# A change to a kernel

A Trainium2 kernel in Tile for eight cores. Each change is traced through the code before it is run; then its result is given, and at the end why.

## The inputs

From the reference program:

~~~python
kernel_name = 'mk_sandwich_d1_jaxref_r8_712bd5'
~~~

The reference program's inputs, by name, type and shape, before any split over the cores:

~~~text
L0_attn_feature: bfloat16 [4, 1024, 128]
L0_attn_wq_w: bfloat16 [128, 128]
L0_attn_wq_b: bfloat16 [128]
L0_attn_w2_w: bfloat16 [128]
L0_attn_w2_b: bfloat16 [1]
L0_attn_ln_g: bfloat16 [128]
L0_attn_ln_b: bfloat16 [128]
L0_ffn_Wq: bfloat16 [128, 128]
L0_ffn_bq: bfloat16 [128]
L0_ffn_Wk: bfloat16 [128, 128]
L0_ffn_bk: bfloat16 [128]
L0_ffn_Wv: bfloat16 [128, 128]
L0_ffn_bv: bfloat16 [128]
L0_ffn_Wo: bfloat16 [128, 128]
L0_ffn_bo: bfloat16 [128]
L0_ffn_Wg: bfloat16 [128, 8]
L0_ffn_bg: bfloat16 [8]
L0_ffn_W1: bfloat16 [8, 128, 512]
L0_ffn_b1: bfloat16 [8, 512]
L0_ffn_W2: bfloat16 [8, 512, 128]
L0_ffn_b2: bfloat16 [8, 128]
L0_ffn_g1: bfloat16 [128]
L0_ffn_be1: bfloat16 [128]
L0_ffn_g2: bfloat16 [128]
L0_ffn_be2: bfloat16 [128]
~~~

## The kernel

This version passes the check below. Parts that the changes do not touch are left out, as marked.

~~~python
import bisect
import itertools
import ml_dtypes
import numpy as np
from concourse import bass, mybir
F32 = mybir.dt.float32
BF = mybir.dt.bfloat16
AF = mybir.ActivationFunctionType
ALU = mybir.AluOpType
AX = mybir.AxisListType
EPS = 1e-5
LA = 26
NQ = 64 + LA
TOL = 0.03
DLO, DHI = 1e-25, 1e30
def input_shard_spec():
    return {"L0_attn_feature": (("core_a", "core_b"), None, None)}
def _bf(a):
    return np.ascontiguousarray(a).astype(ml_dtypes.bfloat16)
def _consts(nc):
    c = {}
    p = np.arange(128)[:, None]
# ... lines 23 to 51 left out
    cosT = np.tile(np.cos(emb).T, (16, 1))
    sinT = np.tile((np.sin(emb) * sgn).T, (16, 1))
# ... lines 54 to 59 left out
class Op:
    def __init__(self, alts, emit, deps=(), first=0.0):
        self.alts, self.emit, self.deps, self.first = alts, emit, list(deps), first
        self.eng = self.start = self.end = None
class Planner:
    MISC = ("vp", "vt", "g3", "g2", "g1", "g0", "sp")
    UNIT = ("g0", "g1", "g2", "sp")
    HOP = 185.0
    OWN = {"pe": 0.0, "act": 130.0, "dve": 130.0, "pool": 130.0}
    GAP = {"pe": 2.0, "act": 4.0, "dve": 4.0, "pool": 30.0}
    def __init__(self, banks):
        self.busy = {e: [] for e in self.OWN}
        self.ops = []
        self.banks = {b: (t, []) for b, t in banks.items()}
        self.held = {}
    def fit(self, eng, ready, cost):
        b = self.busy[eng]
        i = bisect.bisect_right(b, (ready, float("inf")))
        if i and b[i - 1][1] > ready:
            ready = b[i - 1][1]
        while i < len(b) and b[i][0] < ready + cost:
            ready = max(ready, b[i][1])
            i += 1
        return ready
    def put(self, o, lo=0.0):
        best = None
        for eng, cost in o.alts:
            r = max(lo, o.first)
            for d in o.deps:
                r = max(r, d.end + (self.OWN[eng] if d.eng == eng else self.HOP))
            c = cost + self.GAP[eng]
            st = self.fit(eng, r, c)
            if best is None or st + c < best[2]:
                best = (eng, st, st + c)
        o.eng, o.start, o.end = best
        bisect.insort(self.busy[o.eng], (o.start, o.end))
    def fixed(self, eng, start, cost, emit):
        o = Op([(eng, cost)], lambda e: emit())
        o.eng, o.start, o.end = eng, start, start + cost
        bisect.insort(self.busy[eng], (o.start, o.end))
        self.ops.append(o)
        return o
    def group(self, ops, bank=None, held=None, names=MISC, slack=60.0):
        lo = 0.0
        while True:
# ... lines 105 to 117 left out
            if bank:
                a, b = ops[bank[0]].start, ops[bank[1]].end + 185.0
                ends = []
                for name in names:
                    t, spans = self.banks[name]
                    c = [e for s_, e in spans if s_ < b and e > a]
                    if a >= t and not c:
                        got = name
                        break
                    ends.append(min(c) if a >= t else t)
                else:
                    nxt = min(ends)
            if nxt is None and held:
                name, i, j, lim = held
                a2, b2 = ops[i].start, ops[j].end
                c = sorted(e for s_, e in self.held.get(name, ()) if s_ < b2 and e > a2)
                if len(c) >= lim:
                    nxt = ops[0].start + max(20.0, c[len(c) - lim] - a2)
            if nxt is None:
                break
            for o in ops:
                self.busy[o.eng].remove((o.start, o.end))
            lo = max(nxt, ops[0].start + 20.0)
        if bank:
            self.banks[got][1].append((a, b))
            for o in ops:
                o.bank = got
        if held:
            self.held.setdefault(held[0], []).append((a2, b2))
        self.ops += ops
        return ops
    def fill_in(self, cost, emit, lo, hi):
        st = self.fit("pe", lo, cost)
        if st + cost > hi:
            return
        for name, (t, spans) in self.banks.items():
            if st >= t and not any(s_ < st + cost + 30 and e > st for s_, e in spans):
                spans.append((st, st + cost + 30))
                self.fixed("pe", st, cost, lambda: emit(name))
                return
    def emit(self):
        for o in sorted(self.ops, key=lambda o: o.start):
            o.emit(o.eng)
def kernel(tc, ins, outs):
    nc = tc.nc
    out = outs[0]
    C = _consts(nc)
    pid = nc.partition_id()
    half = pid % 2
    A = lambda k: ins["L0_attn_" + k]
    Fi = lambda k: ins["L0_ffn_" + k]
    V, G, S_, T_ = nc.vector, nc.gpsimd, nc.scalar, nc.tensor
    cp = tc.tile_pool(name="const", bufs=1)
    const = cp.__enter__()
    def ct(shape, dt, name):
        return const.tile(shape, dt, name=name)
# ... lines 174 to 187 left out
    W = {}
    for nm in ("Wq", "Wk", "Wv", "Wo"):
        W[nm] = ct([128, 128], BF, nm)
        nc.sync.dma_start(out=W[nm][:], in_=Fi(nm)[:, :])
    rows = ct([64, 128], BF, "rows")
    G.memset(rows[:], 0.0)
# ... lines 194 to 197 left out
    nc.sync.dma_start(out=rope[:], in_=C["rope"][:, :, :])
    bc = {}
    for nm, v in [("lng", A("ln_g")), ("lnb", A("ln_b")), ("bo", Fi("bo")), ("g1", Fi("g1")), ("be1", Fi("be1")),
                  ("g2", Fi("g2")), ("be2", Fi("be2"))]:
        t = ct([128, 128], BF, "bc_" + nm)
        nc.sync.dma_start(out=t[:], in_=v[:].partition_broadcast(128))
        bc[nm] = t
    bgb = ct([128, 8], BF, "bgb")
    nc.sync.dma_start(out=bgb[:], in_=Fi("bg")[:].partition_broadcast(128))
# ... lines 207 to 216 left out
    a = 64
    while a < 1024:
        s = 16 if a < 160 else 26
        seq.append((a, s))
        a += s
    NS = len(seq)
    UT = ct([128, 1024 + 128], BF, "UT")
    QT = ct([128, 1024 + 128], BF, "QT")
    KT = [ct([128, 129], BF, "KT%d" % i) for i in range(2)]
# ... lines 226 to 236 left out
    epst = ct([128, 1], F32, "epst")
    V.memset(epst[:], EPS)
    onesb = ct([128, 1], BF, "onesb")
    V.memset(onesb[:], 1.0)
# ... lines 241 to 255 left out
    uTo = ct([128, 4, 128], BF, "uTo")
    x2o = ct([128, 4, 128], F32, "x2o")
    uo = ct([128, 4, 128], BF, "uo")
    ropeo = ct([128, 2, 512], F32, "ropeo")
    x1 = ct([128, 4, 128], F32, "x1")
    x1T = ct([128, 512], BF, "x1T")
    x1Tf = ct([128, 512], F32, "x1Tf")
# ... lines 263 to 268 left out
    ubo = ct([128, 4, 128], F32, "ubo")
    comb = ct([128, 4, 8], F32, "comb")
    wgf = ct([128, 8], F32, "wgf")
    bgf = ct([128, 8], F32, "bgf")
    wk_cm = tc.tile_pool(name="work", bufs=1)
    work = wk_cm.__enter__()
    psA = tc.tile_pool(name="psA", bufs=1, space=bass.MemoryType.PSUM)
    pa = psA.__enter__()
# ... lines 277 to 279 left out
    def misc(shape, dt):
        return pa.tile(shape, dt, name="misc", tag="g%d" % next(turn), bufs=1)
    def rstd(dst, var):
        G.tensor_tensor(dst, var, nhalf[:, 0:var.shape[-1]], ALU.pow)
    def eps_(var, e=V):
        e.tensor_scalar(var, var, EPS, None, ALU.add)
    stx = work.tile([128, 8, 6], F32, name="stx")
    mvx = work.tile([128, 8, 2], F32, name="mvx")
    rsx = work.tile([128, 8], F32, name="rsx")
    fTt = [ct([128, 128], BF, "fTt%d" % i) for i in range(8)]
    V.tensor_copy(qf[:], colq[:])
    def f_norm(t):
        V.tensor_scalar(ftok[:, t, :], xt[:, t, :], mvx[:, t, 0:1], rsx[:, t:t + 1], ALU.subtract, ALU.mult)
    def f_stats(t):
        V.bn_stats(stx[:, t, :], xt[:, t, :])
        V.bn_aggr(mvx[:, t, :], stx[:, t, :])
        eps_(mvx[:, t, 1:2])
    f_stats(0)
    f_stats(1)
    rstd(rsx[:, 0:2], mvx[:, 0:2, 1])
    f_norm(0)
    f_norm(1)
    V.tensor_copy(KT[0][0:64, 0:128], ftok[0:64, 0, :])
    tps = []
    for t in range(2):
        tp = misc([128, 128], BF)
        T_.transpose(tp[:], ftok[:, t, :], ident)
        tps.append(tp)
    for t in range(2):
        S_.copy(fTt[t][:], tps[t][:])
    V.tensor_copy(UT[:, 0:64], tps[0][:, 0:64])
    for t in range(2):
# ... lines 312 to 315 left out
    TEND = NS * T0 + 1100.0
    P = Planner({"g0": 0.0, "g1": 0.0, "g2": 0.0, "g3": 0.0, "sp": TEND, "vt": TEND, "vp": TEND})
    def bank(name, shape, dt):
        return pa.tile(shape, dt, name="bk", tag=name, bufs=1)
    def alts(eng, cost):
        return list(zip(eng, cost)) if isinstance(eng, tuple) else [(eng, cost)]
    def op(eng, cost, emit, deps=(), first=0.0):
        f = emit if isinstance(eng, tuple) else (lambda e: emit())
        return P.group([Op(alts(eng, cost), f, deps, first)])[0]
    def pe_misc(cost, mk, deps, readers, first=0.0):
        box = {}
        ops = []
        def em(e):
            box["t"] = mk(lambda shape, dt: bank(ops[0].bank, shape, dt))
        ops.append(Op(alts("pe", cost), em, deps, first))
        for eng, c, fn in readers:
            ops.append(Op(alts(eng, c), (lambda e, fn=fn: fn(box["t"])), [ops[0]]))
        return P.group(ops, bank=(0, len(ops) - 1))[1:]
    def pe_copy(cost, mk, deps, dst, src=lambda t: t[:], first=0.0, c=(150, 158)):
        box = {}
        ops = []
        def em(e):
            box["t"] = mk(lambda shape, dt: bank(ops[0].bank, shape, dt))
        def cp_(e):
            (V.tensor_copy if e == "dve" else S_.copy)(dst, src(box["t"]))
        ops.append(Op(alts("pe", cost), em, deps, first))
        ops.append(Op([("dve", c[0]), ("act", c[1])], cp_, [ops[0]]))
        return P.group(ops, bank=(0, 1))[1]
    def setup():
        def mk(misc):
            t = misc([128, 64], BF)
            T_.transpose(t[:], rows[:], ident[0:64, 0:64])
            return t
        def rdr(t):
            V.tensor_copy(cols[:], t[:])
            V.tensor_copy(colb[:], cols[:])
        c_ = pe_misc(60, mk, [], [("dve", 250, rdr)])[-1]
        def mk2(misc):
            t = misc([128, 2], F32)
            T_.matmul(t[:], lhsT=perm, rhs=colb[:, 0:2], start=True, stop=True)
            return t
        b_ = pe_misc(60, mk2, [c_], [("dve", 70, lambda t: V.tensor_copy(bsw[:], t[:]))])[-1]
        h_ = None
        def swp():
            for nm in ("Wq", "Wk"):
                src = W[nm][:].rearrange("p (h s j) -> p h s j", h=16, s=2)
                G.tensor_copy(Wsw[nm][:, :, 0, :], src[:, :, 1, :])
                G.tensor_copy(Wsw[nm][:, :, 1, :], src[:, :, 0, :])
        s_ = op("pool", 700, swp)
        def ro():
            for j in range(2):
                G.tensor_copy(ropeo[:, j, :].rearrange("p (i c) -> p i c", i=4).unsqueeze(2),
                              rope[:, j, :].rearrange("p (i h c) -> p i h c", i=4, h=2)[:, :, H, :])
        r_ = op("pool", 1100, ro)
        op("pool", 250, lambda: G.tensor_copy(identf[:], ident))
        op("pool", 300, lambda: (G.tensor_copy(wgf[:], wg[:]), G.tensor_copy(bgf[:], bgb[:])))
        bvb = ct([128, 128], BF, "bvb")
        v_ = op("pool", 500, lambda: G.tensor_scalar(bvb[:], ident, 0.0, cols[:, 2:3], ALU.mult, ALU.add), [c_])
        def mk3(misc):
            t = misc([128, 128], F32)
            T_.matmul(t[:], lhsT=bvb[:], rhs=W["Wo"][:], start=True, stop=True)
            return t
        pe_misc(107, mk3, [v_], [("dve", 202, lambda t: V.tensor_tensor(bos[:], t[:], bc["bo"][:], ALU.add))])
        return c_, b_, h_, s_, r_
    H = bass.ds(half, 1)
    Wsw = {nm: ct([128, 16, 2, 4], BF, nm + "sw") for nm in ("Wq", "Wk")}
    def bn(src, st, mv, deps, first=0.0):
        d = op("dve", 202, lambda: V.bn_stats(st, src), deps, first)
        d = bn.mean = op("dve", 75, lambda: V.bn_aggr(mv, st), [d])
        return op(("dve", "pool"), (69, 120), lambda e: eps_(mv[:, 1:2], VG[e]), [d])
    def front(t):
        s_ = bn(xt[:, t, :], stx[:, t, :], mvx[:, t, :], [])
        p_ = op("pool", 505, lambda: rstd(rsx[:, t:t + 1], mvx[:, t, 1:2]), [s_])
        n_ = op("dve", 110, lambda: f_norm(t), [p_])
        def mk(misc):
            tp = misc([128, 128], BF)
            T_.transpose(tp[:], ftok[:, t, :], ident)
            return tp
        c_ = pe_copy(107, mk, [n_], fTt[t][:])
        def mk2(misc):
            qp = misc([128, 128], F32)
            T_.matmul(qp[:], lhsT=wq[:], rhs=fTt[t][:], start=True, stop=True)
            return qp
# ... lines 399 to 401 left out
    VG = {"dve": V, "pool": G}
    kdone, vdone, qmdone = {}, {}, {}
    x2done, utdone = {}, {}
    def stats(src, tag, dep):
        st = work.tile([128, 6], F32, name="st" + tag)
        mv = work.tile([128, 2], F32, name="mv" + tag)
        rs = work.tile([128, 1], F32, name="rs" + tag)
        a_ = bn(src, st[:], mv[:], dep)
        m_ = bn.mean
        return mv[:, 0:1], rs, m_, op("pool", 505, lambda: rstd(rs[:], mv[:, 1:2]), [a_])
    def ln_affine(src, dst, g, b, tag, dep):
        mu, rs, m_, r_ = stats(src, tag, dep)
        d = op("dve", 263, lambda: V.scalar_tensor_tensor(dst, src, mu, g, ALU.subtract, ALU.mult), [m_])
        return op("dve", 263, lambda: V.scalar_tensor_tensor(dst, dst, rs[:], b, ALU.mult, ALU.add), [d, r_])
    def post(t, first, setup_ops):
        c_, b_, h_, sw_, ro_ = setup_ops
        th = work.tile([128, 128], F32, name="th%d" % t)
        y = work.tile([128, 128], F32, name="y%d" % t)
        o1 = work.tile([128, 128], F32, name="o1%d" % t)
        def mk(misc):
            tp = misc([128, 128], BF)
            T_.transpose(tp[:], UT[:, t * 128:(t + 1) * 128], ident)
            return tp
        r = pe_misc(107, mk, [], [("act", 158, lambda tp: S_.activation(th[:], tp[:], AF.Tanh))], first=first)[-1]
        d = op("dve", 202, lambda: V.scalar_tensor_tensor(y[:], th[:], 1.0, ftok[:, t, :], ALU.add, ALU.mult), [r])
        d = ln_affine(y[:], o1[:], bc["lng"][:], bc["lnb"][:], "a%d" % t, [d])
        mu, rs, m_, r_ = stats(o1[:], "b%d" % t, [d])
        d = op("dve", 194, lambda: V.tensor_scalar(o1[:], o1[:], mu, None, ALU.subtract), [m_])
        d = op("dve", 263, lambda: V.scalar_tensor_tensor(x2[:, t, :], o1[:], rs[:], xt[:, t, :], ALU.mult, ALU.add), [d, r_])
        x2done[t] = d
        mu3, rs3, m_, d = stats(x2[:, t, :], "c%d" % t, [d])
        d = op("dve", 256, lambda: V.tensor_scalar(ut[:, t, :], x2[:, t, :], mu3, rs3[:], ALU.subtract, ALU.mult), [d])
        utdone[t] = d
        def mk2(misc):
            tp = misc([128, 128], BF)
            T_.transpose(tp[:], ut[:, t, :], ident)
            return tp
        ud = pe_copy(107, mk2, [d], uT[:, t * 128:(t + 1) * 128])
        sl = slice(t * 128, (t + 1) * 128)
        t1 = work.tile([128, 128], F32, name="t1%d" % t)
        t2 = work.tile([128, 128], F32, name="t2%d" % t)
        def mk3(misc):
            p = misc([128, 2, 128], F32)
            T_.matmul(p[:, 0, :], lhsT=W["Wk"][:], rhs=uT[:, sl], start=True, stop=True)
            T_.matmul(p[:, 1, :], lhsT=Wsw["Wk"][:].rearrange("p a b c -> p (a b c)"), rhs=uT[:, sl], start=True, stop=True)
            return p
        r = pe_misc(214, mk3, [ud, b_, sw_], [
            ("dve", 263, lambda p: V.scalar_tensor_tensor(t1[:], p[:, 0, :], cols[:, 1:2], rope[:, 0, sl], ALU.add, ALU.mult)),
            ("dve", 263, lambda p: V.scalar_tensor_tensor(t2[:], p[:, 1, :], bsw[:, 1:2], rope[:, 1, sl], ALU.add, ALU.mult))])
        kdone[t] = op(("dve", "pool"), (202, 409), lambda e: VG[e].tensor_tensor(kT[:, sl], t1[:], t2[:], ALU.add), r)
        def mk4(misc):
            p = misc([128, 128], F32)
            T_.matmul(p[:], lhsT=uT[:, sl], rhs=W["Wv"][:], start=True, stop=True)
            return p
        vdone[t] = pe_copy(107, mk4, [ud], Vaug[:, t, :, 0:8], lambda p: p[:].rearrange("p (h j) -> p h j", h=16), c=(202, 158))
        if t % 2 == 1:
# ... lines 458 to 461 left out
            q1 = work.tile([128, 128], F32, name="q1%d" % t)
            q2 = work.tile([128, 128], F32, name="q2%d" % t)
            qb = work.tile([128, 128], BF, name="qb%d" % t)
            def mk5(misc):
                p = misc([128, 2, 128], F32)
                T_.matmul(p[:, 0, :], lhsT=W["Wq"][:], rhs=uTo[:, i, :], start=True, stop=True)
                T_.matmul(p[:, 1, :], lhsT=Wsw["Wq"][:].rearrange("p a b c -> p (a b c)"), rhs=uTo[:, i, :], start=True, stop=True)
                return p
            r = pe_misc(214, mk5, [g_, ro_], [
                ("dve", 263, lambda p: V.scalar_tensor_tensor(q1[:], p[:, 0, :], cols[:, 0:1], ropeo[:, 0, osl], ALU.add, ALU.mult)),
                ("dve", 263, lambda p: V.scalar_tensor_tensor(q2[:], p[:, 1, :], bsw[:, 0:1], ropeo[:, 1, osl], ALU.add, ALU.mult))])
            d = op(("dve", "pool"), (202, 409), lambda e: VG[e].tensor_tensor(qb[:], q1[:], q2[:], ALU.add), r)
            ds_ = [op("dve", 335, lambda r4=r4: V.tensor_tensor(
                Qm[:, i, 4 * r4:4 * r4 + 4, :], qb[:].unsqueeze(1).to_broadcast([128, 4, 128]),
                dm[:, 4 * r4:4 * r4 + 4, :], ALU.mult), [d]) for r4 in range(4)]
            qmdone[i] = ds_
            def own():
                G.tensor_copy(x2o[:, i, :].unsqueeze(1), x2[:].rearrange("p (i h) c -> p i h c", i=4)[:, i, H, :])
                G.tensor_copy(uo[:, i, :].unsqueeze(1), ut[:].rearrange("p (i h) c -> p i h c", i=4)[:, i, H, :])
                G.tensor_add(ubo[:, i, :], uo[:, i, :], bos[:])
            op("pool", 850, own, [utdone[t], x2done[t]])
    NB = 15
    vdone_ = {}
    RES = [ct([128, 128], BF, "RES%d" % i) for i in range(NB)]
    OKT = [ct([128, 128], BF, "OKT%d" % i) for i in range(NB)]
    KC = [ct([128, 129], BF, "KC%d" % i) for i in range(NB)]
    EC = [ct([128, 128], BF, "EC%d" % i) for i in range(NB)]
# ... lines 489 to 492 left out
    def verify(j, first):
        a = 64 * (j + 1)
        kc, ec = KC[j], EC[j]
        rz = work.tile([128, 1], F32, name="rz%d" % j)
        res, ok = RES[j], OKT[j]
        free = [op("pool", 420, lambda: (G.memset(kc[:, 128:129], 1.0), G.tensor_copy(ec[:, 0:64], ident[:, 0:64])))]
        def mk(misc):
            tp = misc([128, 128], BF)
            T_.transpose(tp[:], UT[:, a - 64:a + 64], ident)
            return tp
        d1 = pe_misc(107, mk, free, [("dve", 131, lambda tp: V.tensor_copy(kc[:, 0:128], tp[:]))], first=first)[-1]
        def mk2(misc):
            p = misc([128, 64], F32)
            T_.matmul(p[:], lhsT=ident, rhs=maskc[:, 0:64], start=True, stop=False)
            T_.matmul(p[:], lhsT=UT[:, a - 64:a + 64], rhs=QT[:, a:a + 64], start=False, stop=True)
            return p
        d2 = pe_misc(107, mk2, free, [("act", 110, lambda p: S_.activation(ec[:, 64:128], p[:], AF.Exp))], first=first)[-1]
        def mk3(misc):
            p = misc([128, 129], F32)
            T_.matmul(p[:], lhsT=flag[:, 0:128], rhs=onehot, start=True, stop=False)
            T_.matmul(p[:], lhsT=ec[:], rhs=kc[:], start=False, stop=True)
            return p
        def rdr(p):
            V.reciprocal(rz[:], p[:, 128:129])
            V.scalar_tensor_tensor(res[:], p[:, 0:128], rz[:], kc[:, 0:128], ALU.mult, ALU.subtract)
        d3 = pe_misc(120, mk3, [d1, d2], [("dve", 470, rdr)])[-1]
        def count():
            V.tensor_scalar(ok[:], res[:], TOL, None, ALU.is_le)
            V.scalar_tensor_tensor(ok[:], res[:], -TOL, ok[:], ALU.is_ge, ALU.mult, accum_out=cnt[:, j:j + 1])
        vdone_[j] = op("dve", 520, count, [d3])
    st_ = dict(units=[], evac=None)
    SC = float(1.0 / np.sqrt(8.0))
    def job(i, kts, firstjob):
# ... lines 526 to 529 left out
        for x, (kt, r) in enumerate(order):
            ub_ = {}
            def s_em(e, kt=kt, r=r, ub_=ub_):
                ub_["s"] = bank(ub_["o"].bank, [128, 512], F32)
                T_.matmul(ub_["s"][:], lhsT=kT[:, kt * 128:(kt + 1) * 128],
                          rhs=Qm[:, i, 4 * r:4 * r + 4, :].rearrange("p h c -> p (h c)"), start=True, stop=True)
            so = Op([("pe", 225)], s_em, [kdone[kt], vdone[kt], qmdone[i][r]])
            ub_["o"] = so
            def e_em(e, ub_=ub_):
                ub_["e"] = work.tile([128, 512], BF, name="eu", tag="eu", bufs=16)
                S_.activation(ub_["e"][:], ub_["s"][:], AF.Exp, scale=SC)
            eo = Op([("act", 478)], e_em, [so])
            def av_em(e, kt=kt, r=r, ub_=ub_, x=x):
                if x == 0:
                    box["acc"] = pa.tile([128, 16, 9], F32, name="acc", tag="acc", bufs=1)
                for c in range(4):
                    h = 4 * r + c
                    T_.matmul(box["acc"][:, h, :], lhsT=ub_["e"][:, c * 128:(c + 1) * 128], rhs=Vaug[:, kt, h, :],
                              start=(x == 0 and c == 0), stop=(x >= n - 4), skip_group_check=True)
            deps = [eo]
            if x == 0 and st_["evac"] is not None:
                deps.append(st_["evac"])
            if lastav is not None:
                deps.append(lastav)
            lastav = Op([("pe", 110)], av_em, deps)
            P.group([so, eo, lastav], bank=(0, 1), held=("eu", 1, 2, 14), names=P.UNIT, slack=900.0)
        part = Oacc[:, i, :, :] if firstjob else work.tile([128, 16, 9], F32, name="part%d_%d" % (i, kts[0]))[:]
        def ev(e):
            (V.tensor_copy if e == "dve" else S_.copy)(part, box["acc"][:])
        st_["evac"] = op(("dve", "act"), (215, 172), ev, [lastav])
        if firstjob:
            odone[i] = st_["evac"]
        else:
            odone[i] = op(("dve", "pool"), (215, 440), lambda e: VG[e].tensor_tensor(
                Oacc[:, i, :, :], part, Oacc[:, i, :, :], ALU.add), [st_["evac"], odone[i]])
        return odone[i]
    odone = {}
    x1done = {}
    def after(i, dep):
        P.HOP = 650.0 if i < 3 else 200.0
        after_(i, dep)
        P.HOP = 185.0
    def after_(i, dep):
        rdn = work.tile([128, 16], F32, name="rdn%d" % i)
        on = work.tile([128, 16, 8], BF, name="on%d" % i)
        onT = work.tile([128, 128], BF, name="onT%d" % i)
        def nrm():
            V.reciprocal(rdn[:], Oacc[:, i, :, 8])
            V.tensor_tensor(on[:], Oacc[:, i, :, 0:8], rdn[:].unsqueeze(2).to_broadcast([128, 16, 8]), ALU.mult)
        d = op("dve", 450, nrm, [dep])
        def mk(misc):
            tp = misc([128, 128], BF)
            T_.transpose(tp[:], on[:].rearrange("p h j -> p (h j)"), ident)
            return tp
        d = pe_misc(107, mk, [d], [("dve", 131, lambda tp: V.tensor_copy(onT[:], tp[:]))])[-1]
        def mk2(misc):
            p = misc([128, 128], F32)
            T_.matmul(p[:], lhsT=onT[:], rhs=W["Wo"][:], start=True, stop=True)
            return p
        d = pe_misc(107, mk2, [d], [("dve", 202, lambda p: V.tensor_tensor(x1[:, i, :], p[:], ubo[:, i, :], ALU.add))])[-1]
        d = ln_affine(x1[:, i, :], x1[:, i, :], bc["g1"][:], bc["be1"][:], "d%d" % i, [d])
        def mk3(misc):
            p = misc([128, 128], F32)
            T_.transpose(p[:], x1[:, i, :], identf[:])
            return p
        sl = slice(i * 128, (i + 1) * 128)
        c1, x1done[i] = pe_misc(300, mk3, [d], [("dve", 202, lambda p: V.tensor_copy(x1T[:, sl], p[:])),
                                                ("dve", 202, lambda p: V.tensor_copy(x1Tf[:, sl], p[:]))])
        def den_ok():
            V.tensor_scalar(dok[i][:], Oacc[:, i, :, 8], DLO, None, ALU.is_ge)
            V.scalar_tensor_tensor(dok[i][:], Oacc[:, i, :, 8], DHI, dok[i][:], ALU.is_le, ALU.mult, accum_out=cnt[:, NB + i:NB + i + 1])
        cdone.append(op("dve", 300, den_ok, [dep]))
    cdone = []
    dok = [ct([128, 16], F32, "dok%d" % i) for i in range(4)]
    def verdict():
        d = op("dve", 89, lambda: V.tensor_reduce(good[:], cnt[:], AX.X, ALU.add), cdone + list(vdone_.values()))
        d = op("dve", 69, lambda: V.tensor_scalar(bad[:], good[:], NB * 128 + 64 - 0.5, None, ALU.is_lt), [d])
        def mk(misc):
            p = misc([1, 1], F32)
            T_.matmul(p[:], lhsT=bad[:], rhs=onesb[:], start=True, stop=True)
            return p
        pe_misc(110, mk, [d], [("dve", 65, lambda p: V.tensor_copy(badi[:], p[:]))])
    def settled(row):
        c_ = [k for k, (a_, s_) in enumerate(seq) if a_ >= row]
        return (c_[0] if c_ else NS) * T0 + 1050.0
    def plan():
        for t in (2, 3):
# ... lines 617 to 621 left out
        def jobs(i, kts):
            e = job(i, kts, not seen[i])
            seen[i] = True
            return e
# ... lines 626 to 635 left out
        P.HOP = 400.0
        for j in range(NB):
            verify(j, TEND + 10000.0 + 2300.0 * j)
        P.HOP = 185.0
        last_ = jobs(3, list(range(8)))
        after(3, last_)
        P.HOP = 230.0
        verdict()
    spb, vpb, vtb = {}, {}, {}
    def pre_s(k):
        spb[k] = bank("sp", [128, NQ], F32)
        T_.matmul(spb[k][:], lhsT=ident, rhs=maskc, start=True, stop=False)
    def chain_s(k):
        a_ = seq[k][0]
        T_.matmul(spb[k][:], lhsT=UT[:, a_ - 64:a_ + 64], rhs=QT[:, a_:a_ + NQ], start=False, stop=True)
    def pre_v(k):
        s_ = seq[k][1]
        vpb[k] = bank("vp", [128, 129], F32)
        T_.matmul(vpb[k][:], lhsT=flag[:, s_:s_ + 128], rhs=onehot, start=True, stop=False)
    def sweep_exp(k):
        S_.activation(Eb[k % 2][:, 64:], spb[k][:], AF.Exp, scale=rd[:, k:k + 1])
    def sweep_v(k):
        s_ = seq[k][1]
        E, K = Eb[k % 2], KT[k % 2]
        vtb[k] = bank("vt", [128, LA + NQ], F32)
        T_.matmul(vtb[k][:], lhsT=K[:, 0:128], rhs=E[:, 64 - LA:], start=True, stop=True)
        T_.matmul(vpb[k][:], lhsT=E[:, s_:s_ + 128], rhs=K[:], start=False, stop=True)
    def sweep_u(k):
        a_ = seq[k][0]
        V.tensor_copy(UT[:, a_ - LA:a_ + NQ], vtb[k][:])
        V.reciprocal(rd[:, k + 1:k + 2], vpb[k][:, 128:129])
    def sweep_k(k):
        V.tensor_scalar(KT[(k + 1) % 2][:, 0:128], vpb[k][:, 0:128], rd[:, k + 1:k + 2], None, ALU.mult)
    def edge_v():
        vtb[NS] = bank("vt", [128, LA + NQ], F32)
        p0 = 64 + 1024 - (seq[-1][0] + seq[-1][1])
        T_.matmul(vtb[NS][:, 0:LA], lhsT=KT[NS % 2][:, 0:128], rhs=ident[:, p0 - LA:p0], start=True, stop=True)
    def edge_u():
        V.tensor_copy(UT[:, 1024 - LA:1024], vtb[NS][:, 0:LA])
    pre_s(0)
    chain_s(0)
    pre_v(0)
    for k in range(NS):
        t = k * T0
        P.fixed("act", t, 222, lambda k=k: sweep_exp(k))
        P.fixed("pe", t + 388, 110, lambda k=k: sweep_v(k))
        P.fixed("dve", t + 632, 262, lambda k=k: sweep_u(k))
        P.fixed("dve", t + 1008, 262, lambda k=k: sweep_k(k))
        if k + 1 < NS:
            P.fixed("pe", t + 510, 40, lambda k=k: pre_s(k + 1))
            P.fixed("pe", t + 985, 42, lambda k=k: chain_s(k + 1))
            P.fixed("pe", t + T0 + 205, 60, lambda k=k: pre_v(k + 1))
    P.fixed("pe", NS * T0 + 190, 40, edge_v)
    P.fixed("dve", NS * T0 + 430, 60, edge_u)
    plan()
    def warm(n):
        P.fill_in(n / 2.4 + 6, lambda b: T_.matmul(bank(b, [128, 512], F32)[:, 0:n], lhsT=ident, rhs=blob[:, 0:n], start=True, stop=True), lo, hi)
    for k in range(NS):
        for n, lo, hi in ((512, k * T0 + 1030, (k + 1) * T0 + 200), (256, k * T0 + 555, k * T0 + 985)):
            warm(n)
    for t in range(2, 8):
        assert fdone[t].end < T0 * min([k for k, (a_, s_) in enumerate(seq) if a_ + NQ > 128 * t and a_ + 64 >= 128 * t])
    P.emit()
    ms_cm.__exit__(None, None, None)
    psA.__exit__(None, None, None)
    wk_cm.__exit__(None, None, None)
    badv = nc.values_load(badi[0:1, 0:1], min_val=0, max_val=128)
    with tc.If(badv > 0, preferred_fallthrough_block=False):
        psF = tc.tile_pool(name="psF", bufs=1, space=bass.MemoryType.PSUM)
        pf = psF.__enter__()
        wkf = tc.tile_pool(name="workf", bufs=1)
        wf = wkf.__enter__()
        ds = bass.ds
        def ft(name, shape, dt=F32):
            return wf.tile(shape, dt, name="f_" + name)
        def fp(shape, dt=F32):
            return pf.tile(shape, dt, name="fp", tag="fp", bufs=1)
        q1c, win, vcol = ft("q1c", [128, 1], BF), ft("win", [128, 64], BF), ft("vcol", [128, 1])
        prod, er, mr, onesr = ft("prod", [128, 64]), ft("er", [1, 65]), ft("mr", [1, 2]), ft("onesr", [1, 128])
        V.memset(onesr[:], 1.0)
        V.tensor_copy(UT[:, 0:64], fTt[0][:, 0:64])
        with tc.For_i(64, 1024, 1) as row:
            V.tensor_copy(q1c[:], QT[:, ds(row, 1)])
            V.tensor_copy(win[:], UT[:, ds(row - 64, 64)])
            p = fp([1, 64])
            T_.matmul(p[:], lhsT=q1c[:], rhs=win[:], start=True, stop=True)
            V.memset(er[:, 64:65], 0.0)
            V.tensor_copy(er[:, 0:64], p[:])
            V.tensor_reduce(mr[:, 0:1], er[:], AX.X, ALU.max, negate=True)
            S_.activation(er[:], er[:], AF.Exp, bias=mr[:, 0:1])
            V.tensor_reduce(mr[:, 1:2], er[:], AX.X, ALU.add)
            V.reciprocal(mr[:, 1:2], mr[:, 1:2])
            V.tensor_scalar(er[:], er[:], mr[:, 1:2], None, ALU.mult)
            pb = fp([128, 64])
            T_.matmul(pb[:], lhsT=onesr[:], rhs=er[:, 0:64], start=True, stop=True)
            V.tensor_tensor(prod[:], pb[:], win[:], ALU.mult)
            V.tensor_reduce(vcol[:], prod[:], AX.X, ALU.add)
            V.tensor_copy(UT[:, ds(row, 1)], vcol[:])
        fk, xk, uk, uTk, ab, kk = (ft(n, [128, 128], BF) for n in ("fk", "xk", "uk", "uTk", "ab", "kk"))
        th, y, x2k, t1, t2 = (ft(n, [128, 128]) for n in ("th", "y", "x2k", "t1", "t2"))
        rk = ft("rk", [128, 2, 128])
        st, mv, rs = ft("st", [128, 6]), ft("mv", [128, 2]), ft("rs", [128, 1])
        mu = mv[:, 0:1]
        def fstats(src):
            V.bn_stats(st[:], src)
            V.bn_aggr(mv[:], st[:])
            eps_(mv[:, 1:2])
            rstd(rs[:], mv[:, 1:2])
        def faffine(a, g, b):
            fstats(a)
            V.scalar_tensor_tensor(a, a, mu, g, ALU.subtract, ALU.mult)
            V.scalar_tensor_tensor(a, a, rs[:], b, ALU.mult, ALU.add)
        def frope(nm, c, dst):
            p = fp([128, 2, 128])
            T_.matmul(p[:, 0, :], lhsT=W[nm][:], rhs=uTk[:], start=True, stop=True)
            T_.matmul(p[:, 1, :], lhsT=Wsw[nm][:].rearrange("p a b c -> p (a b c)"), rhs=uTk[:], start=True, stop=True)
            V.scalar_tensor_tensor(t1[:], p[:, 0, :], cols[:, c:c + 1], rk[:, 0, :], ALU.add, ALU.mult)
            V.scalar_tensor_tensor(t2[:], p[:, 1, :], bsw[:, c:c + 1], rk[:, 1, :], ALU.add, ALU.mult)
            V.tensor_tensor(dst, t1[:], t2[:], ALU.add)
        one = lambda a: a.unsqueeze(1)
        with tc.For_i(0, 8, 1) as t:
# ... lines 757 to 761 left out
            T_.transpose(p[:], ab[:], ident)
            S_.activation(th[:], p[:], AF.Tanh)
            V.scalar_tensor_tensor(y[:], th[:], 1.0, fk[:], ALU.add, ALU.mult)
            faffine(y[:], bc["lng"][:], bc["lnb"][:])
            fstats(y[:])
            V.tensor_scalar(y[:], y[:], mu, None, ALU.subtract)
            V.scalar_tensor_tensor(x2k[:], y[:], rs[:], xk[:], ALU.mult, ALU.add)
            fstats(x2k[:])
            V.tensor_scalar(uk[:], x2k[:], mu, rs[:], ALU.subtract, ALU.mult)
            V.tensor_copy(x2[:, ds(t, 1), :], one(x2k[:]))
            V.tensor_copy(ut[:, ds(t, 1), :], one(uk[:]))
# ... lines 773 to 779 left out
            T_.matmul(p[:], lhsT=uTk[:], rhs=W["Wv"][:], start=True, stop=True)
            V.tensor_copy(Vaug[:, ds(t, 1), :, 0:8], one(p[:].rearrange("p (h j) -> p h j", h=16)))
        dk, qh, on = ft("dk", [128, 128], BF), ft("qh", [128, 128], BF), ft("on", [128, 16, 8], BF)
        vh, Ok, nm = ft("vh", [128, 8, 9], BF), ft("Ok", [128, 16, 9]), ft("nm", [128, 1])
        ef, eT, rdn = ft("ef", [128, 1024], BF), ft("eT", [128, 8, 128], BF), ft("rdn", [128, 16])
        with tc.For_i(0, 4, 1) as i:
            V.tensor_copy(uTk[:], uT[:, ds(i * 256 + half * 128, 128)])
            V.tensor_copy(one(x2k[:]), x2[:, ds(i * 2 + half, 1), :])
            V.tensor_copy(x2o[:, ds(i, 1), :], one(x2k[:]))
            V.tensor_copy(one(uk[:]), ut[:, ds(i * 2 + half, 1), :])
            V.tensor_copy(rk[:], ropeo[:, :, ds(i * 128, 128)])
            frope("Wq", 0, kk[:])
            with tc.For_i(0, 16, 1) as h:
                V.tensor_copy(one(dk[:]), dm[:, ds(h, 1), :])
                V.tensor_tensor(qh[:], kk[:], dk[:], ALU.mult)
                V.tensor_copy(vh[:].unsqueeze(2), Vaug[:, :, ds(h, 1), :])
                sp_ = pf.tile([128, 1024], F32, name="fS", tag="fS", bufs=1)
                for c in range(2):
                    T_.matmul(sp_[:, c * 512:(c + 1) * 512], lhsT=qh[:], rhs=kT[:, c * 512:(c + 1) * 512], start=True, stop=True)
                V.tensor_reduce(nm[:], sp_[:], AX.X, ALU.max, negate=True)
                V.tensor_scalar(nm[:], nm[:], SC, None, ALU.mult)
                S_.activation(ef[:], sp_[:], AF.Exp, scale=SC, bias=nm[:])
                eP = pf.tile([128, 8, 128], BF, name="eP", tag="eP", bufs=1)
                for kt in range(8):
                    T_.transpose(eP[:, kt, :], ef[:, kt * 128:(kt + 1) * 128], ident)
                V.tensor_copy(eT[:], eP[:])
                oP = fp([128, 9])
                for kt in range(8):
                    T_.matmul(oP[:], lhsT=eT[:, kt, :], rhs=vh[:, kt, :], start=(kt == 0), stop=(kt == 7))
                V.tensor_copy(Ok[:, ds(h, 1), :], one(oP[:]))
            V.reciprocal(rdn[:], Ok[:, :, 8])
            V.tensor_tensor(on[:], Ok[:, :, 0:8], rdn[:].unsqueeze(2).to_broadcast([128, 16, 8]), ALU.mult)
            p = fp([128, 128], BF)
            T_.transpose(p[:], on[:].rearrange("p h j -> p (h j)"), ident)
            V.tensor_copy(kk[:], p[:])
            V.tensor_tensor(y[:], uk[:], bos[:], ALU.add)
            p = fp([128, 128])
            T_.matmul(p[:], lhsT=kk[:], rhs=W["Wo"][:], start=True, stop=True)
            V.tensor_tensor(y[:], p[:], y[:], ALU.add)
            faffine(y[:], bc["g1"][:], bc["be1"][:])
            V.tensor_copy(x1[:, ds(i, 1), :], one(y[:]))
            p = fp([128, 128])
            T_.transpose(p[:], y[:], identf[:])
            V.tensor_copy(x1T[:, ds(i * 128, 128)], p[:])
            V.tensor_copy(x1Tf[:, ds(i * 128, 128)], p[:])
        psF.__exit__(None, None, None)
        wkf.__exit__(None, None, None)
    mine = ct([128, 4, 128], BF, "mine")
    every = ct([128, 4, 8, 128], BF, "every")
    ac = ct([128, 4, 128], F32, "ac")
    combb = ct([128, 4, 8], BF, "combb")
    cTs = ct([8, 512], BF, "cTs")
    lg = ct([128, 4, 8], F32, "lg")
    m8 = ct([128, 4, 8], F32, "m8")
    df = ct([128, 3, 4], F32, "df")
    c2_ = ct([128, 4, 8], F32, "c2_")
    def gate_top():
        lp = pc.tile([128, 4, 8], F32, name="lp", tag="y", bufs=2)
        for i in range(4):
            T_.matmul(lp[:, i, :], lhsT=x1Tf[:, i * 128:(i + 1) * 128], rhs=wgf[:], start=True, stop=True)
        V.tensor_tensor(lg[:], lp[:], bgf[:].unsqueeze(1).to_broadcast([128, 4, 8]), ALU.add)
        for i in range(4):
            V.max(m8[:, i, :], lg[:, i, :])
        V.tensor_tensor(df[:, 0, :], m8[:, :, 1], m8[:, :, 0], ALU.subtract)
    def gate_weights():
        wide = lambda a: a.unsqueeze(2).to_broadcast([128, 4, 8])
        V.tensor_scalar(df[:, 2, :], df[:, 1, :], 0.5, 0.5, ALU.mult, ALU.add)
        V.tensor_scalar(df[:, 0, :], df[:, 1, :], -1.0, None, ALU.mult)
        V.tensor_tensor(c2_[:], lg[:], wide(m8[:, :, 1]), ALU.is_ge)
        V.tensor_tensor(comb[:], lg[:], wide(m8[:, :, 0]), ALU.is_ge)
        V.tensor_tensor(c2_[:], c2_[:], wide(df[:, 2, :]), ALU.mult)
        V.tensor_tensor(comb[:], comb[:], wide(df[:, 0, :]), ALU.mult)
        V.tensor_tensor(comb[:], comb[:], c2_[:], ALU.add)
    psC = tc.tile_pool(name="psC", bufs=1, space=bass.MemoryType.PSUM)
    pc = psC.__enter__()
    wk2 = tc.tile_pool(name="work2", bufs=1)
    work = wk2.__enter__()
    mm_cm = tc.manual_schedule()
    mm_cm.__enter__()
    hps, hss = {}, {}
    def up(e, f, c0, c1):
        hps[e, f, c0] = pc.tile([128, 512], F32, name="hp", tag="h", bufs=4)
        T_.matmul(hps[e, f, c0][:, 0:c1 - c0], lhsT=w1[:, e, f * 128:(f + 1) * 128], rhs=x1T[:, c0:c1], start=True, stop=True)
    def act(e, f, c0, c1):
        if e not in hss:
            hss[e] = work.tile([128, 4, 512], BF, name="hs", tag="hs", bufs=2)
        S_.activation(hss[e][:, f, c0:c1], hps[e, f, c0][:, 0:c1 - c0], AF.Gelu, bias=cols[:, 32 + e * 4 + f:33 + e * 4 + f])
    def down(e, tiles):
        yp = pc.tile([128, 4, 128], F32, name="yp", tag="y", bufs=2)
        for i in tiles:
            for f in range(4):
                T_.matmul(yp[:, i, :], lhsT=hss[e][:, f, i * 128:(i + 1) * 128], rhs=w2[:, e, f, :], start=(f == 0), stop=(f == 3))
        for i in tiles:
            V.scalar_tensor_tensor(ac[:, i, :], yp[:, i, :], comb[:, i, e:e + 1], ac[:, i, :], ALU.mult, ALU.add)
    halves = ((0, 256), (256, 512))
    for f in range(4):
        up(0, f, 0, 512)
    gate_top()
    for e in range(8):
        if e < 7:
            for f in range(4):
                act(e, f, 0, 512)
                if e == 0 and f == 1:
                    S_.activation(df[:, 1, :], df[:, 0, :], AF.Tanh, scale=0.5)
            if e == 0:
                gate_weights()
                V.tensor_copy(combb[:], comb[:])
                cT = pc.tile([8, 512], BF, name="cT", tag="y", bufs=2)
                for i in range(4):
                    T_.transpose(cT[:, i * 128:(i + 1) * 128], combb[:, i, :], ident)
                V.tensor_copy(cTs[:], cT[:])
            for f in range(4):
                up(e + 1, f, *((0, 512) if e < 6 else halves[0]))
            if e == 0:
                yb = pc.tile([128, 4, 128], F32, name="yb", tag="y", bufs=2)
                for i in range(4):
                    T_.matmul(yb[:, i, :], lhsT=cTs[:, i * 128:(i + 1) * 128], rhs=b2[:], start=True, stop=True)
                V.tensor_tensor(ac[:], yb[:], x1[:], ALU.add)
            down(e, range(4))
        else:
            for f in range(4):
                act(e, f, *halves[0])
            for f in range(4):
                up(e, f, *halves[1])
            for f in range(4):
                act(e, f, *halves[1])
    P = Planner({})
    t6 = 0.0
    def down_mm(e, tiles):
        yp = pc.tile([128, 4, 128], F32, name="yp", tag="y", bufs=2)
        for i in tiles:
            for f in range(4):
                T_.matmul(yp[:, i, :], lhsT=hss[e][:, f, i * 128:(i + 1) * 128], rhs=w2[:, e, f, :], start=(f == 0), stop=(f == 3))
        return yp
    yps = [down_mm(7, (0, 1)), down_mm(7, (2, 3))]
    fin = {}
    for g, t0 in ((0, 0.0), (1, 1650.0)):
        for i in (2 * g, 2 * g + 1):
            a = ac[:, i, :]
            d = op("dve", 263, lambda i=i, a=a, g=g: V.scalar_tensor_tensor(
                a, yps[g][:, i, :], comb[:, i, 7:8], a, ALU.mult, ALU.add), [], first=t0)
            d = ln_affine(a, a, bc["g2"][:], bc["be2"][:], "e%d" % i, [d])
            mu, rs, m_, r_ = stats(a, "f%d" % i, [d])
            d = op("dve", 194, lambda a=a, mu=mu: V.tensor_scalar(a, a, mu, None, ALU.subtract), [m_])
            op("dve", 263, lambda i=i, a=a, rs=rs: V.scalar_tensor_tensor(
                mine[:, i, :], a, rs[:], x2o[:, i, :], ALU.mult, ALU.add), [d, r_])
    P.emit()
    mm_cm.__exit__(None, None, None)
    with tc.collective(replica_groups=[list(range(8))], shared_outs=[every[:]], sems=4) as cc:
        incs = []
        for i in range(4):
            incs.append(cc.remote_dma_broadcast_einops(
                every[:, i, :, :], mine[:, i, :], remote_sem=cc.sems[i], repeat="R p f -> S p R f"))
        for i in range(4):
            cc.wait_inc(cc.sems[i], incs[i], acquire=[every[:, i, :, :]])
    for i in range(4):
        dst = out.rearrange("b (i h p) d -> i p b h d", i=4, h=2, p=128)[i]
        for q in range(2):
            (nc.sync if q else nc.scalar).dma_start(
                out=dst[:, :, q, :], in_=every[:, i, :, :].rearrange("p (b h) d -> p b h d", h=2)[:, :, q, :])
    psC.__exit__(None, None, None)
    wk2.__exit__(None, None, None)
    cp.__exit__(None, None, None)
~~~

## The check

Each version is built for the chip and then run in the instruction-level simulator with its race detector on. The run must end, and the outputs must be finite and agree with the reference within bounds. A version can fail by a data race, a semaphore race, a deadlock, NaN or inf, wrong values, a read of memory that it has not written, or a refusal by the build. The simulator fills memory that was never written with NaN and refuses most reads of bytes that still belong to an earlier tile. Tile gives a tile its slot at its first write; tiles of one tag take their slots in the order in which the code first writes them, while other ready work may be reordered; a deadlock over slots is found when the kernel is built. The race detector takes semaphore waits and drains, with what follows from them, as order. Queue order serves between TensorE's matmuls and transposes, except in the row-tile case below; on another engine it does not order a compute instruction's write after an earlier compute instruction's read, whatever the distance. It also counts as data races, when nothing orders them, two engines on one PSUM bank and 32-partition quadrant, reads included; two matmuls from different row tiles of one tiling mode into one bank and quadrant; and two Pool instructions in which different Q7 cores both read or both write the same 16 partitions, the cores being counted from each operand's start partition. A wait on an engine's compute instruction covers its earlier compute instructions. Most reads of SBUF or PSUM bytes last written under another tensor's name are refused, padding included.

## Change 1, to the kernel above

~~~diff
--- before.py
+++ after.py
@@ -693,12 +693,18 @@
     for k in range(NS):
         for n, lo, hi in ((512, k * T0 + 1030, (k + 1) * T0 + 200), (256, k * T0 + 555, k * T0 + 985)):
             warm(n)
+    t = TEND + 40000.0
+    while t < x1done[3].end - 150:
+        lo, hi = t, t + 700.0
+        warm(256)
+        t += 260.0
     for t in range(2, 8):
         assert fdone[t].end < T0 * min([k for k, (a_, s_) in enumerate(seq) if a_ + NQ > 128 * t and a_ + 64 >= 128 * t])
     P.emit()
     ms_cm.__exit__(None, None, None)
     psA.__exit__(None, None, None)
     wk_cm.__exit__(None, None, None)
+    nc.scalar.preload_act_table_set("gelu_and_others")
     badv = nc.values_load(badi[0:1, 0:1], min_val=0, max_val=128)
     with tc.If(badv > 0, preferred_fallthrough_block=False):
         psF = tc.tile_pool(name="psF", bufs=1, space=bass.MemoryType.PSUM)
@@ -822,6 +828,7 @@
             T_.transpose(p[:], y[:], identf[:])
             V.tensor_copy(x1T[:, ds(i * 128, 128)], p[:])
             V.tensor_copy(x1Tf[:, ds(i * 128, 128)], p[:])
+        nc.scalar.preload_act_table_set("gelu_and_others")
         psF.__exit__(None, None, None)
         wkf.__exit__(None, None, None)
     mine = ct([128, 4, 128], BF, "mine")
@@ -834,7 +841,7 @@
     df = ct([128, 3, 4], F32, "df")
     c2_ = ct([128, 4, 8], F32, "c2_")
     def gate_top():
-        lp = pc.tile([128, 4, 8], F32, name="lp", tag="y", bufs=2)
+        lp = pc.tile([128, 4, 8], F32, name="lp", tag="c", bufs=1)
         for i in range(4):
             T_.matmul(lp[:, i, :], lhsT=x1Tf[:, i * 128:(i + 1) * 128], rhs=wgf[:], start=True, stop=True)
         V.tensor_tensor(lg[:], lp[:], bgf[:].unsqueeze(1).to_broadcast([128, 4, 8]), ALU.add)
@@ -870,7 +877,7 @@
             for f in range(4):
                 T_.matmul(yp[:, i, :], lhsT=hss[e][:, f, i * 128:(i + 1) * 128], rhs=w2[:, e, f, :], start=(f == 0), stop=(f == 3))
         for i in tiles:
-            V.scalar_tensor_tensor(ac[:, i, :], yp[:, i, :], comb[:, i, e:e + 1], ac[:, i, :], ALU.mult, ALU.add)
+            V.scalar_tensor_tensor(ac[:, i, :], yp[:, i, :], comb[:, i, e:e + 1], (ac if e else x1)[:, i, :], ALU.mult, ALU.add)
     halves = ((0, 256), (256, 512))
     for f in range(4):
         up(0, f, 0, 512)
@@ -879,23 +886,26 @@
         if e < 7:
             for f in range(4):
                 act(e, f, 0, 512)
-                if e == 0 and f == 1:
+                if e < 1:
+                    up(e + 1, f, 0, 512)
+                if e == 1 and f == 0:
                     S_.activation(df[:, 1, :], df[:, 0, :], AF.Tanh, scale=0.5)
-            if e == 0:
-                gate_weights()
-                V.tensor_copy(combb[:], comb[:])
-                cT = pc.tile([8, 512], BF, name="cT", tag="y", bufs=2)
+                    gate_weights()
+                    V.tensor_copy(combb[:], comb[:])
+            if e > 0:
+                for f in range(4):
+                    up(e + 1, f, *((0, 512) if e < 6 else halves[0]))
+            if e == 1:
+                cT = pc.tile([8, 512], BF, name="cT", tag="c", bufs=1)
                 for i in range(4):
                     T_.transpose(cT[:, i * 128:(i + 1) * 128], combb[:, i, :], ident)
                 V.tensor_copy(cTs[:], cT[:])
-            for f in range(4):
-                up(e + 1, f, *((0, 512) if e < 6 else halves[0]))
-            if e == 0:
-                yb = pc.tile([128, 4, 128], F32, name="yb", tag="y", bufs=2)
+            down(e, range(4))
+            if e == 1:
+                yb = pc.tile([128, 4, 128], F32, name="yb", tag="c", bufs=1)
                 for i in range(4):
                     T_.matmul(yb[:, i, :], lhsT=cTs[:, i * 128:(i + 1) * 128], rhs=b2[:], start=True, stop=True)
-                V.tensor_tensor(ac[:], yb[:], x1[:], ALU.add)
-            down(e, range(4))
+                V.tensor_tensor(ac[:], yb[:], ac[:], ALU.add)
         else:
             for f in range(4):
                 act(e, f, *halves[0])
@@ -904,7 +914,7 @@
             for f in range(4):
                 act(e, f, *halves[1])
     P = Planner({})
-    t6 = 0.0
+    P.busy["act"].append((0.0, 1500.0))
     def down_mm(e, tiles):
         yp = pc.tile([128, 4, 128], F32, name="yp", tag="y", bufs=2)
         for i in tiles:
@@ -912,17 +922,39 @@
                 T_.matmul(yp[:, i, :], lhsT=hss[e][:, f, i * 128:(i + 1) * 128], rhs=w2[:, e, f, :], start=(f == 0), stop=(f == 3))
         return yp
     yps = [down_mm(7, (0, 1)), down_mm(7, (2, 3))]
-    fin = {}
-    for g, t0 in ((0, 0.0), (1, 1650.0)):
+    either = ("dve", "pool"), (69, 120)
+    junk = work.tile([128, 128], BF, name="junk", tag="junk", bufs=1)
+    def row_stats(a, tag, d, acc):
+        nm = work.tile([128, 4], F32, name="nm" + tag)
+        if acc is None:
+            mu, rs, m_, r_ = stats(a, tag, [d])
+            return mu, rs, m_, r_
+        m_ = op(*either, lambda e: VG[e].tensor_scalar(nm[:, 0:1], acc, -1.0 / 128, None, ALU.mult), [d])
+        q_ = op("act", 300, lambda: S_.activation(junk[:], a, AF.Square, bias=nm[:, 0:1], accum_out=nm[:, 1:2]), [m_])
+        v_ = op(*either, lambda e: VG[e].tensor_scalar(nm[:, 2:3], nm[:, 1:2], 1.0 / 128, EPS, ALU.mult, ALU.add), [q_])
+        return nm[:, 0:1], nm[:, 3:4], m_, op("pool", 505, lambda: rstd(nm[:, 3:4], nm[:, 2:3]), [v_])
+    for g, t0 in ((0, 0.0), (1, 1900.0)):
         for i in (2 * g, 2 * g + 1):
             a = ac[:, i, :]
-            d = op("dve", 263, lambda i=i, a=a, g=g: V.scalar_tensor_tensor(
-                a, yps[g][:, i, :], comb[:, i, 7:8], a, ALU.mult, ALU.add), [], first=t0)
-            d = ln_affine(a, a, bc["g2"][:], bc["be2"][:], "e%d" % i, [d])
-            mu, rs, m_, r_ = stats(a, "f%d" % i, [d])
-            d = op("dve", 194, lambda a=a, mu=mu: V.tensor_scalar(a, a, mu, None, ALU.subtract), [m_])
+            acc = work.tile([128, 2], F32, name="acc%d" % i)
+            acc1 = None if g == 0 else acc[:, 0:1]
+            acc2 = acc[:, 1:2]
+            d = op("dve", 263, lambda i=i, a=a, g=g, acc1=acc1: V.scalar_tensor_tensor(
+                a, yps[g][:, i, :], comb[:, i, 7:8], a, ALU.mult, ALU.add, accum_out=acc1), [], first=t0)
+            mu, rs, m_, r_ = row_stats(a, "e%d" % i, d, acc1)
+            d = op("dve", 263, lambda a=a, mu=mu, g=g: V.scalar_tensor_tensor(
+                a, a, mu, bc["g2"][:], ALU.add if g else ALU.subtract, ALU.mult), [m_])
+            d = op("dve", 263, lambda a=a, rs=rs, acc2=acc2: V.scalar_tensor_tensor(
+                a, a, rs, bc["be2"][:], ALU.mult, ALU.add, accum_out=acc2), [d, r_])
+            nm, rs, m_, r_ = row_stats(a, "f%d" % i, d, acc2)
+            def cen(e, a=a, nm=nm):
+                if e == "act":
+                    S_.activation(a, a, AF.Identity, bias=nm)
+                else:
+                    V.tensor_scalar(a, a, nm, None, ALU.add)
+            d = op(("act", "dve"), (300, 196), cen, [m_])
             op("dve", 263, lambda i=i, a=a, rs=rs: V.scalar_tensor_tensor(
-                mine[:, i, :], a, rs[:], x2o[:, i, :], ALU.mult, ALU.add), [d, r_])
+                mine[:, i, :], a, rs, x2o[:, i, :], ALU.mult, ALU.add), [d, r_])
     P.emit()
     mm_cm.__exit__(None, None, None)
     with tc.collective(replica_groups=[list(range(8))], shared_outs=[every[:]], sems=4) as cc:
~~~

### Trace

1. The diff, hunk by hunk.
 - Planner tail: a `while` loop adds 256-column `warm` matmuls after `TEND + 40000`, on the `P.banks` tags.
 - `preload_act_table_set("gelu_and_others")` is added twice: before `values_load` and at the end of the `If`.
 - `lp`, `cT` and `yb` move from tag "y" to a new tag "c", bufs=1.
 - `down` takes `(ac if e else x1)` as its addend.
 - Expert loop: `up(1, f)` is interleaved with `act(0, f)`. The Tanh on `df`, `gate_weights()` and the `combb` copy move from e == 0 to e == 1, f == 0. `cT` and `yb` move to e == 1, and `yb` now adds to `ac`.
 - Final Planner: an act busy span is added, `row_stats` uses `accum_out` and an ACT Square, and `cen` runs on ACT or DVE. New tiles are `nm*`, `acc*` and `junk`.

2. Warm loop. `warm` reads `lo, hi` from the enclosing scope, and the loop sets both before each call. The first trip has lo = TEND + 40000 and hi = lo + 700, and t then grows by 260, so the loop ends. Could a fill take a bank between a matmul and its reader? `fill_in` requires `not any(s_ < st + cost + 30 and e > st ...)` over spans that already hold every planned group through its last reader plus 185. Emission is sorted by start, so each fill falls outside those tenancies. `rhs=blob[:, 0:n]` is an operand that existing fills already read. This closes.

3. Table preloads. They name no tensor. The Trainium skill says a load copies a backing slot into the active tables and that the back end places a load before each activation that needs one. An early load of the set changes no printed operand.

4. PSUM in `psC`: tag "h" has 4 banks, "y" has 2 and "c" has 1, so 7 of 8. `cT` is [8, 512] BF, 1024 bytes; `yb` is 4*128*4 = 2048 bytes, exactly one bank. Order on "c" is `lp` (read by the `lg` add and gone), `cT` (read into `cTs`), then `yb`. Each has its reader traced before the next is first written, so no slot cycle arises.

5. Expert loop, e = 0, by hand. Before the loop come `up(0, 0..3)` and `gate_top()`, which writes `lg`, `m8` and `df[:, 0, :]`. For f = 0..3 the trip issues `act(0, f, 0, 512)` and then, as `e < 1`, `up(1, f, 0, 512)`.
 The "h" tag has four slots: `up(1, 0)` takes the slot of `hps[0, 0, 0]` after `act(0, 0)` has read it. No cycle.
 The test `if e == 1 and f == 0` is false. `if e > 0` is false. The next `if e == 1` is false. Then `down(e, range(4))` runs with e = 0.

6. What does `down(0)` read? Its line is `V.scalar_tensor_tensor(ac[:, i, :], yp[:, i, :], comb[:, i, e:e + 1], (ac if e else x1)[:, i, :], ALU.mult, ALU.add)`.
 With e = 0 the addend is `x1`, written by the first half, so that operand closes. `yp` is written by the 16 matmuls above it. `comb[:, i, 0:1]` is the remaining operand.

7. Who writes `comb`? The tile is made by `comb = ct([128, 4, 8], F32, "comb")`, with no memset on the printed lines. The only printed writes are in `gate_weights`: `V.tensor_tensor(comb[:], lg[:], wide(m8[:, :, 0]), ALU.is_ge)` and the two after it.
 In the kernel before the change `gate_weights()` ran under `if e == 0`, ahead of `down(0)`. After the change it is called at one place only, under `if e == 1 and f == 0`, which follows `down(0)` in the code.
 Could reordering put the write first? The loop is traced under `tc.manual_schedule()`, and dependencies follow tracing order: the later write of `comb` becomes a write after the reads of `down(0)`. No schedule can make the read see it.

8. Could an omitted line initialise `comb`? The omitted parts after its declaration are in the PSUM setup, the early transposes, `front`, `post`, the tiles just before `verify`, `job`, `plan` and the fallback loops. The printed parts of those concern normalisation, attention and fallback. None shows a use of `comb`, and the old order needed no earlier write. The verdict rests on the printed writes.

9. Consequence. For i = 0..3, DVE reads column 0 of `comb`, whose bytes in the "const" pool have no earlier write under that name. The check fills such bytes with NaN and lists a read of unwritten memory as a failure of its own. The read happens on every run, at the first expert.

10. Trip e = 1: `act(1, 0)`, Tanh, `gate_weights`, `combb`, the rest of `act(1, f)`, `up(2, f)`, `cT`, `cTs`, `down(1)`, then `yb` added to `ac`. Here `comb` is written before `down(1)`. Trip e = 6 issues `up(7, f, 0, 256)`; e = 7 issues the second halves. Those trips are consistent; only e = 0 lacks its weight.

11. Final section, signs. In group 0 the first statistics give the positive mean with `subtract`; elsewhere `nm` is the negated mean with `add`. These agree. For g == 0 `row_stats` hands back `rs` as a bare tile where the old code wrote `rs[:]`; whether the builder takes that as a scalar is not shown.

12. Does Square read `a` before it is overwritten? Both `q_` and the centring op depend only on `m_`. For i = 0: `d` is 0–267, `bn_stats` 397–603, `bn_aggr` 733–812, eps 942–1015, rstd 1200–1735, the first affine 1015–1282, the second 1920–2187. `m_` is then 2317–2390 on DVE. `q_` on ACT starts at 2390 + 185 = 2575. `cen` on DVE can start at 2390 + 130 = 2520 and ends earlier than on ACT, so it is emitted before the Square. The Square then sees centred data and subtracts the mean again, giving variance plus mean squared. For i = 2 the same 130 against 185 offset puts the first affine ahead of its Square (5191 against 5246). The size of that error depends on `g2`, `be2` and the row means, which are not shown.

13. Ranking. The `comb` read in `down(0)` is certain on every schedule and precedes the final section, so it is met before any wrong variance in step 12. The bare `rs` of step 11 would be a build matter but rests on unseen builder behaviour. The forecast is a refused read of never-written memory, with NaN as its form if it were let through.

Verdict before the run: it reads memory that it has not written, or goes out of bounds (chance of passing: 4 in 100).

### Result

The version read memory that it had not written, or went out of bounds.

~~~text
concourse.bass_interp.WorkerFailure: Worker process crashed during simulation: 1 (exit code 1), 2 (exit code 1), 3 (exit code 1), 4 (exit code 1), 5 (exit code 1), 6 (exit code 1), 7 (exit code 1), 8 (exit code 1)
Worker 1 raised RuntimeError: Attempt to read data for sbuf tensor comb_218 (id: 62) accessed memory that's uninitialized
(The other workers' errors are in this exception's `raised`, and on stderr.)
~~~

## Trying a fix

Steps 6 to 9 found it: `comb_218` is `comb`, read as column 0 by `down(0)` before `gate_weights()` at e == 1 writes it. The Tanh and weights must precede `down(0)`'s reads of `comb`; e == 0, f == 1 does that. Step 12's late Square needs the overwrites behind `q_`.

~~~diff
--- before.py
+++ after.py
@@ -889,5 +889,5 @@
                 if e < 1:
                     up(e + 1, f, 0, 512)
-                if e == 1 and f == 0:
+                if e == 0 and f == 1:
                     S_.activation(df[:, 1, :], df[:, 0, :], AF.Tanh, scale=0.5)
                     gate_weights()
@@ -933,5 +933,5 @@
         q_ = op("act", 300, lambda: S_.activation(junk[:], a, AF.Square, bias=nm[:, 0:1], accum_out=nm[:, 1:2]), [m_])
         v_ = op(*either, lambda e: VG[e].tensor_scalar(nm[:, 2:3], nm[:, 1:2], 1.0 / 128, EPS, ALU.mult, ALU.add), [q_])
-        return nm[:, 0:1], nm[:, 3:4], m_, op("pool", 505, lambda: rstd(nm[:, 3:4], nm[:, 2:3]), [v_])
+        return nm[:, 0:1], nm[:, 3:4], q_, op("pool", 505, lambda: rstd(nm[:, 3:4], nm[:, 2:3]), [v_])
     for g, t0 in ((0, 0.0), (1, 1900.0)):
         for i in (2 * g, 2 * g + 1):
~~~

`gate_top()` has written `df[:, 0, :]`, `lg` and `m8`, so the weights are complete before `down(0)`; `cT` still finds `combb` at e == 1. Returning `q_` places each affine or centring write after its Square in emission order. No tile or bank is added. The remaining risk lies in the accumulator outputs and final statistics, which the stopped run did not reach; a pass is likely. Chance of passing: 85 in 100.

The patched version passed the check.

The pass confirms that `comb` is now written before expert 0's use and that step 11's bare `rs` works; the patched version was not run on a chip. The first edit cures the fault and gives up the weights' later place. No run tested the `q_` edit alone. It gives up no real overlap, since both operations use the same bytes of `ac` and Tile orders them either way; it only sets which comes first.

## Why change 1 failed

A read takes only what was written earlier in program order, and the check refuses most reads of bytes never written. Before the change, `gate_weights()` ran under `if e == 0`, ahead of `down(0)`.

A chip would be harmed too (not run): by the code, expert 0 would be weighted by whatever SBUF held, and those sums go through `ac` into `mine` and the output.

The trace in hindsight. The forecast was right. Step 7 decided it: the one call of `gate_weights()` comes after `down(0)`. The message settles the doubt in step 8 about left-out lines, on which that step partly rested.

Step 12 names a second fault, a Square reading data already centred or scaled; its figures are Planner estimates, and part of `group` is left out. The patched version orders the overwrites after the Square by `q_`, whatever those figures are. The failing version stopped earlier.

To carry over. When a change moves the call that fills a tile to a later trip of an unrolled loop, look for each reader of that tile in the earlier trips and check that it moved behind the fill as well, or that another write of the value it needs still comes before it.
